# Moving the router's logits and row maxima out of the per-batch routing scratch into spare columns of the constants tile

A Trainium2 kernel in raw Bass, reviewed for correctness before it was run.

## The reference

~~~python
import numpy as np
import jax
import jax.numpy as jnp
def _softmax(x, axis=-1):
    return jax.nn.softmax(x, axis=axis)
def _gelu(x):
    return jax.nn.gelu(x, approximate=True)
def _silu(x):
    return jax.nn.silu(x)
def _sigmoid(x):
    return jax.nn.sigmoid(x)
def _layernorm(x, axis=-1, eps=1e-05):
    m = jnp.mean(x, axis=axis, keepdims=True)
    v = jnp.var(x, axis=axis, keepdims=True)
    return (x - m) / jnp.sqrt(v + eps)
def _scatter_add(tgt, idx, src, axis=0):
    return tgt.at[idx].add(src)
def _segment_sum(src, seg, n):
    return jax.ops.segment_sum(src, seg, n)
kernel_name = 'mk_adaln_d1_jaxref_r8_88c12a'
def setup_inputs(seed: int=0):
    np.random.seed(seed)
    _w = jnp.asarray
    def _L0_attn_setup():
        import math
        import jax, jax.numpy as jnp
        import numpy as np
        B, T, D = (2, 256, 256)
        NH, NKV = (32, 8)
        HD = D // NH
        key = jax.random.key(seed)
        kx, kq, kk, kv, ko = jax.random.split(key, 5)
        s = 1.0 / math.sqrt(D)
        return {'x': jax.random.normal(kx, (B, T, D), dtype=jnp.float32), 'wq': jax.random.normal(kq, (D, NH * HD), dtype=jnp.float32) * s, 'wk': jax.random.normal(kk, (D, NKV * HD), dtype=jnp.float32) * s, 'wv': jax.random.normal(kv, (D, NKV * HD), dtype=jnp.float32) * s, 'wo': jax.random.normal(ko, (NH * HD, D), dtype=jnp.float32) * s}
    _L0_attn_in = _L0_attn_setup()
    def _L0_ffn_setup():
        import jax, jax.numpy as jnp
        import numpy as np
        TOP_K = 4
        key = jax.random.key(seed)
        ks = jax.random.split(key, 8)
        B, S, D, E, H, HS = (2, 256, 256, 16, 128, 512)
        scaled = lambda k, shape, fan: jax.random.normal(k, shape, jnp.float32) * fan ** (-0.5)
        return {'x': jax.random.normal(ks[0], (B, S, D), jnp.float32), 'w_router': scaled(ks[1], (D, E), D), 'we1': scaled(ks[2], (E, D, H), D), 'we3': scaled(ks[3], (E, D, H), D), 'we2': scaled(ks[4], (E, H, D), H), 'ws1': scaled(ks[5], (D, HS), D), 'ws3': scaled(ks[6], (D, HS), D), 'ws2': scaled(ks[7], (HS, D), HS)}
    _L0_ffn_in = _L0_ffn_setup()
    _L0_c = _w((lambda *s: np.random.randn(*s).astype(np.float32) * 0.05)(2, 256))
    _L0_wmod = _w((lambda *s: np.random.randn(*s).astype(np.float32) * 0.05)(256, 6 * 256) * 256 ** (-0.5))
    _d = {'L0_attn_x': _L0_attn_in['x'], 'L0_attn_wq': _L0_attn_in['wq'], 'L0_attn_wk': _L0_attn_in['wk'], 'L0_attn_wv': _L0_attn_in['wv'], 'L0_attn_wo': _L0_attn_in['wo'], 'L0_ffn_w_router': _L0_ffn_in['w_router'], 'L0_ffn_we1': _L0_ffn_in['we1'], 'L0_ffn_we3': _L0_ffn_in['we3'], 'L0_ffn_we2': _L0_ffn_in['we2'], 'L0_ffn_ws1': _L0_ffn_in['ws1'], 'L0_ffn_ws3': _L0_ffn_in['ws3'], 'L0_ffn_ws2': _L0_ffn_in['ws2'], 'L0_c': _L0_c, 'L0_wmod': _L0_wmod}
    _x0 = _d['L0_attn_x']
    _d['L0_attn_x'] = jax.random.normal(jax.random.fold_in(jax.random.key(seed), 1), (2, 1024, 256), dtype=_x0.dtype)
    del _x0
    return _d
def reference(L0_attn_x, L0_attn_wq, L0_attn_wk, L0_attn_wv, L0_attn_wo, L0_ffn_w_router, L0_ffn_we1, L0_ffn_we3, L0_ffn_we2, L0_ffn_ws1, L0_ffn_ws3, L0_ffn_ws2, L0_c, L0_wmod):
    def _L0_attn_ref(x, wq, wk, wv, wo):
        import math
        import jax, jax.numpy as jnp
        import numpy as np
        B, T, D = (2, 256, 256)
        NH, NKV = (32, 8)
        HD = D // NH
        bsz, seqlen, _ = x.shape
        q = (x @ wq).reshape(bsz, seqlen, NH, HD).transpose(0, 2, 1, 3)
        k = (x @ wk).reshape(bsz, seqlen, NKV, HD).transpose(0, 2, 1, 3)
        v = (x @ wv).reshape(bsz, seqlen, NKV, HD).transpose(0, 2, 1, 3)
        rep = NH // NKV
        k = jnp.repeat(k, rep, axis=1)
        v = jnp.repeat(v, rep, axis=1)
        att = jnp.einsum('bhqd,bhkd->bhqk', q.astype(jnp.float32), k.astype(jnp.float32)) / math.sqrt(HD)
        mask = jnp.triu(jnp.ones((seqlen, seqlen), dtype=bool), k=1)
        att = jnp.where(mask[None, None, :, :], -jnp.inf, att)
        att = jax.nn.softmax(att, axis=-1)
        y = jnp.einsum('bhqk,bhkd->bhqd', att, v.astype(jnp.float32)).astype(q.dtype)
        y = y.transpose(0, 2, 1, 3).reshape(bsz, seqlen, NH * HD)
        return y @ wo
    def _L0_ffn_ref(x, w_router, we1, we3, we2, ws1, ws3, ws2):
        import jax, jax.numpy as jnp
        import numpy as np
        TOP_K = 4
        B, S, D = x.shape
        T = B * S
        E = w_router.shape[1]
        xt = x.reshape(T, D)
        probs = jax.nn.softmax(xt @ w_router, axis=-1)
        top_w, top_i = jax.lax.top_k(probs, TOP_K)
        top_w = top_w / jnp.sum(top_w, axis=-1, keepdims=True)
        cw = jnp.zeros((T, E), xt.dtype).at[jnp.arange(T)[:, None], top_i].add(top_w)
        g = jax.nn.silu(jnp.einsum('td,edh->teh', xt, we1)) * jnp.einsum('td,edh->teh', xt, we3)
        g = g * cw[:, :, None]
        moe_out = jnp.einsum('teh,ehd->td', g, we2)
        shared = jax.nn.silu(xt @ ws1) * (xt @ ws3) @ ws2
        k = TOP_K
        out = shared / (k + 1) + moe_out * (k / (k + 1))
        return out.reshape(B, S, D)
    x = L0_attn_x
    mod = (_silu(L0_c) @ L0_wmod).reshape(L0_c.shape[0], 6, 1, -1)
    sa, ca, ga, sb, cb, gb = (mod[:, 0], mod[:, 1], mod[:, 2], mod[:, 3], mod[:, 4], mod[:, 5])
    ga = (2 * (ga >= 0) - 1) * jnp.maximum(jnp.abs(ga), 0.25)
    gb = (2 * (gb >= 0) - 1) * jnp.maximum(jnp.abs(gb), 0.25)
    h = _layernorm(x, axis=-1) * (1 + ca) + sa
    x = x + ga * _L0_attn_ref(h, L0_attn_wq, L0_attn_wk, L0_attn_wv, L0_attn_wo)
    h = _layernorm(x, axis=-1) * (1 + cb) + sb
    x = x + gb * _L0_ffn_ref(h, L0_ffn_w_router, L0_ffn_we1, L0_ffn_we3, L0_ffn_we2, L0_ffn_ws1, L0_ffn_ws3, L0_ffn_ws2)
    return x
_drawn_inputs = setup_inputs
def setup_inputs(seed=0):
    import zlib
    import numpy as np
    out = dict(_drawn_inputs(seed))
    spreads = {}
    factors = {}
    for name, (base, spread) in spreads.items():
        noise = np.random.default_rng([zlib.crc32(name.encode()), seed]).standard_normal(out[name].shape)
        drawn = base * np.exp(spread * noise) if base else spread * noise
        out[name] = jnp.asarray(drawn.astype(out[name].dtype))
    for name, factor in factors.items():
        out[name] = (out[name] * factor).astype(out[name].dtype)
    return out
~~~

## The kernel before

This version failed with a data race:

~~~text
RaceCondition: Single-core race (core 0)
WRITE(scratch) without proper synchronization with prior op WRITE(scratch) which is Activation instruction #466, but this WRITE is only synchronized with Activation instructions through #465.
Prior Instruction I-8182 : ACT Activation wait:S[logits_ready]>=2 out=[dt.float32@scratch_set:[[1536, 128], [1, 128]]] in=[dt.float32@scratch_set:[[1536, 128], [1, 128]], 0, 1, 0] func=ActivationFunctionType.Exp  update:S[logits_exp]++1
Current Instruction I-8184 : ACT Activation wait:S[up_full]>=1 out=[dt.float32@scratch_set:[[1536, 128], [1, 512]]] in=[dt.float32@psum_set:[[4096, 128], [1, 512]], 0, 1, 0] func=ActivationFunctionType.Silu  update:S[silu_done]++1
~~~

Parts that the change does not touch are left out, as marked.

~~~python
import math
from contextlib import ExitStack
import concourse.bass as bass
from concourse import mybir
F32 = mybir.dt.float32
F32R = mybir.dt.float32r
U32 = mybir.dt.uint32
ALU = mybir.AluOpType
ACT = mybir.ActivationFunctionType
AX = mybir.AxisListType
P = 128
B, T, D = 2, 1024, 256
NH, NKV, HD = 32, 8, 8
REP = NH // NKV
DC = D // P
TT = 512
TJ = TT // P
NT = B * T // P
NPASS = B * T // TT
GROUPS = B * NKV
TC = T // P
E, H, HS, TOPK = 16, 128, 512, 4
NS = HS // H
TILES = T * TOPK // P + E - 1
NTILE = B * TILES
ROUTES = TC * TOPK
WCOLS = DC * 2 * H + D
W13 = DC * 2 * H
EPS = 1e-5
SCALE = HD ** -0.5
LEAST = -3.0e38
PROD = 4 * HD
STACK = PROD + 2
SPAN, BEFORE, STEP, LATER = 4, 50, 33, 27
assert SPAN * (P // 2 - PROD) == P
STEPS = [(0, c, c * P) for c in range(TC // 2)] + [(1, c, max(0, c - TC // 2) * P) for c in range(TC)]
NSTEP = len(STEPS)
WIDE = [(P, (0, 2), (0, 4, 2), 0, 0, True), (2 * P, (0, 2), (2, 3, 1), 0, 2, False),
        (2 * P, (0, 2), (1, 2, 1), 0, 0, True), (4 * P, (0, 1), (4, 5, 1), 0, 1, False),
        (4 * P, (0, 1), (3, 4, 1), 0, 0, True), (4 * P, (1, 2), (4, 5, 1), 0, 1, False),
        (4 * P, (1, 2), (3, 4, 1), 0, 0, True), (P, (0, 2), (4, 8, 2), 4, 0, True),
        (2 * P, (0, 2), (6, 7, 1), 4, 2, False), (2 * P, (0, 2), (5, 6, 1), 4, 0, True),
        (4 * P, (0, 1), (7, 8, 1), 4, 0, True), (4 * P, (1, 2), (7, 8, 1), 4, 0, True)]
NARROW = [(hp, hh, i) for i in (5, 6, 7) for hh in range(2) for hp in range(2)]
NPAIR = len(WIDE)
SLOTS = 3
FIRST, AHEAD = 5, 6
NBUF = 3
LAG = 2
assert len(NARROW) == NPAIR and NSTEP == NPAIR and NSTEP % (LAG + 1) == 0
class Chain:
    def __init__(self, eng, sem, start):
        self.eng, self.sem, self.count, self.start = eng, sem, 0, start
    def link(self, ins):
        self.count += 1
        ins.then_inc(self.sem, 1)
        self.eng.wait_ge(self.sem, self.start + self.count)
def block_kernel(nc, x_in, wq_in, wk_in, wv_in, wo_in, wr_in, we1_in, we3_in, we2_in,
                 ws1_in, ws3_in, ws2_in, c_in, wmod_in, out):
    m_dram = nc.dram_tensor("max_rows", (GROUPS, 2, REP * TC, 4, 32), F32, kind="Internal").ap()
    y_dram = nc.dram_tensor("y_sums", (GROUPS, P, T), F32, kind="Internal").ap()
    r_dram = nc.dram_tensor("row_reciprocals", (1, NH, T), F32, kind="Internal").ap()
    x_view = x_in.rearrange("b (n p) d -> p (b n) d", p=P)
    out_view = out.rearrange("b (n p) d -> p (b n) d", p=P)
    whole = ExitStack()
    with whole:
        def sb(stack, name, shape, dt):
            return stack.enter_context(nc.sbuf_tensor(name, shape, dt))
        def sem(name):
            return whole.enter_context(nc.semaphore(name))
        psum = whole.enter_context(nc.psum_tensor("psum", [P, 8, 512], F32))
        bank = [psum[:, i, :] for i in range(8)]
        k_bank = 7
        def xt_bank(n):
            return 4 if n == 2 else 0
        def v_bank(n):
            return 6 if n <= 2 else 7
        x_sb = sb(whole, "x_sb", [P, NT, D], F32)
        w_hi = sb(whole, "w_hi", [P, NS, WCOLS], F32R)
        w_lo = sb(whole, "w_lo", [P, NS, WCOLS], F32R)
        g_rows = sb(whole, "g_rows", [P, 2, B, D], F32)
        xn = sb(whole, "xn", [P, 2, TJ, D], F32)
        posi = sb(whole, "posi", [P, B, ROUTES], U32)
        top_i = sb(whole, "top_i", [P, TC, 8], U32)
        of_tile = sb(whole, "of_tile", [P, NTILE + 2], U32)
        wts = sb(whole, "wts", [P, B, TC, TOPK], F32)
        consts = g_rows[:].rearrange("p g b d -> p (g b d)")
        earlier, ones, lower_e = consts[:, 0:P], consts[:, P:2 * P], consts[:, 2 * P:4 * P].rearrange("p (e f) -> p e f", e=E)
        zeros, iota16, tops, tile_no = consts[:, 4 * P:6 * P], consts[:, 6 * P:6 * P + E], consts[:, 784:792], consts[:, 792:792 + TILES]
        xs = [nc.dram_tensor(f"x_sorted{b}", (TILES * P, D), F32, kind="Internal").ap() for b in range(B)]
        ys = [nc.dram_tensor(f"y_sorted{b}", (TILES * P, D), F32, kind="Internal").ap() for b in range(B)]
        gate = sb(whole, "gate", [P, 2, B, D], F32)
        modc = sb(whole, "modc", [P, B, 2, DC, 2], F32)
        ident = sb(whole, "ident", [P, P], F32)
        wo_sb = sb(whole, "wo_sb", [P, DC, D], F32)
        wr_sb = sb(whole, "wr_sb", [P, DC, E], F32)
        stats = sb(whole, "stats", [P, NT, 6], F32)
        mv = sb(whole, "mv", [P, NT, 2], F32)
        sd = sb(whole, "sd", [P, NT], F32)
        rstd = sb(whole, "rstd", [P, NT], F32)
        def settled(eng):
            eng.sem_inc(passed, 1)
        passed = sem("passed")
        def moments(dve, link, tile):
            settled(dve)
            for j in range(TJ):
                ins = dve.bn_stats(stats[:, tile + j, :], x_sb[:, tile + j, :])
            link(ins)
        def deviations(dve, link, b, sqrt_ready, sqrt_done):
            tiles = slice(b * TC, (b + 1) * TC)
            settled(dve)
            for j in range(b * TC, (b + 1) * TC):
                ins = dve.bn_aggr(mv[:, j, :], stats[:, j, :])
            link(ins)
            dve.tensor_scalar(sd[:, tiles], mv[:, tiles, 1], EPS, None, ALU.add).then_inc(sqrt_ready, 1)
            dve.wait_ge(sqrt_done, b + 1)
            link(dve.reciprocal(rstd[:, tiles], sd[:, tiles]))
        def square_roots(act, b, ready, done):
            tiles = slice(b * TC, (b + 1) * TC)
            act.wait_ge(ready, b + 1)
            act.activation(sd[:, tiles], sd[:, tiles], ACT.Sqrt).then_inc(done, 1)
        def normalise(dve, tile, xn):
            for j in range(TJ):
                ins = dve.tensor_scalar(xn[:, j, :], x_sb[:, tile + j, :], mv[:, tile + j, 0:1],
                                        rstd[:, bass.ds(tile + j, 1)], ALU.subtract, ALU.mult)
            return ins
        lg_ready, lg_exp, hits_s, rank_full, pos_ready, of_tile_s = [sem(n) for n in (
            "logits_ready", "logits_exp", "hits_ready", "rank_full", "pos_ready", "of_tile_ready")]
        zero_out, consts_s = sem("zeros_out"), sem("consts_ready")
        class Routing:
            def __init__(self, b, scratch):
                def part(at, *shape):
                    flat = scratch[:, at:at + math.prod(shape)]
                    if len(shape) == 1:
                        return flat
                    if len(shape) == 2:
                        return flat.rearrange("p (a c) -> p a c", c=shape[1])
                    return flat.rearrange("p (a c d) -> p a c d", c=shape[1], d=shape[2])
                self.b = b
                self.lg, self.top, self.top_f = part(0, TC, E), part(128, TC, 8), part(192, TC, 8)
                self.hit, self.hits, self.over = part(256, TC, TOPK, E), part(768, TC, E), part(896, E, TC)
                self.place, self.before_e = part(1024, TC, E), part(1152, E, E)
                self.lmax, self.wsum, self.tiles, self.first, self.end = [part(1408 + 16 * k, n) for k, n in enumerate((TC, TC, E, E, E))]
                self.at, self.under, self.expert = part(1488, ROUTES), part(256, TILES, E), part(1408, TILES)
            def logits(self, dve, link, psum_logits):
                link(dve.tensor_reduce(out=self.lmax, in_=psum_logits, axis=AX.X, op=ALU.max))
                dve.tensor_tensor(out=self.lg, in0=psum_logits, in1=self.lmax.unsqueeze(2).to_broadcast([P, TC, E]),
                                  op=ALU.subtract).then_inc(lg_ready, 1)
            def best(self, dve, link):
                dve.wait_ge(lg_exp, self.b + 1)
                settled(dve)
                for j in range(TC):
                    ins = dve.max(self.top[:, j, :], self.lg[:, j, :])
                link(ins)
                settled(dve)
                for j in range(TC):
                    ins = dve.max_index(top_i[:, j, :], self.top[:, j, :], self.lg[:, j, :])
                link(ins)
                link(dve.tensor_copy(self.top_f, top_i[:]))
            def chosen(self, dve, link):
                dve.wait_ge(consts_s, 8)
                for r in range(TOPK):
                    ins = dve.tensor_tensor(out=self.hit[:, :, r, :], in0=iota16.unsqueeze(1).to_broadcast([P, TC, E]),
                                            in1=self.top_f[:, :, r:r + 1].to_broadcast([P, TC, E]), op=ALU.is_equal)
                link(ins)
                dve.tensor_reduce(out=self.hits, in_=self.hit.rearrange("p j r e -> p j e r"), axis=AX.X, op=ALU.add)\
                    .then_inc(hits_s, 1)
                link(dve.tensor_reduce(out=self.wsum, in_=self.top[:, :, 0:TOPK], axis=AX.X, op=ALU.add))
                link(dve.reciprocal(self.wsum, self.wsum))
                link(dve.tensor_scalar(self.wsum, self.wsum, float(TOPK), None, ALU.mult))
                link(dve.tensor_tensor(out=wts[:, self.b], in0=self.top[:, :, 0:TOPK],
                                       in1=self.wsum.unsqueeze(2).to_broadcast([P, TC, TOPK]), op=ALU.mult))
            def ranks(self, pe, to):
                hits = self.hits.rearrange("p j e -> p (j e)")
                pe.wait_ge(hits_s, self.b + 1)
                pe.matmul(to[:, 0:P], earlier, hits, start=True, stop=False, skip_group_check=True)
                for k in range(1, TC):
                    pe.matmul(to[:, k * E:P], ones, hits[:, 0:P - k * E], start=False, stop=(k == TC - 1), skip_group_check=True)
                for j in range(TC):
                    last = pe.matmul(to[:, P:P + E], ones, hits[:, j * E:(j + 1) * E], start=(j == 0), stop=(j == TC - 1),
                                     skip_group_check=True)
                last.then_inc(rank_full, 1)
            def firsts(self, dve, link, psum_ranks):
                dve.wait_ge(rank_full, self.b + 1)
                link(dve.tensor_tensor(out=self.over, in0=psum_ranks[:, P:P + E].unsqueeze(2).to_broadcast([P, E, TC]),
                                       in1=tops.unsqueeze(1).to_broadcast([P, E, TC]), op=ALU.is_gt))
                link(dve.tensor_reduce(out=self.tiles, in_=self.over, axis=AX.X, op=ALU.add))
                link(dve.tensor_tensor(out=self.before_e, in0=lower_e, in1=self.tiles.unsqueeze(1).to_broadcast([P, E, E]), op=ALU.mult))
                link(dve.tensor_reduce(out=self.first, in_=self.before_e, axis=AX.X, op=ALU.add))
                link(dve.tensor_tensor(out=self.end, in0=self.first, in1=self.tiles, op=ALU.add))
                link(dve.tensor_scalar(self.first, self.first, float(P), None, ALU.mult))
                link(dve.tensor_tensor(out=self.place, in0=psum_ranks[:, 0:P].rearrange("p (j e) -> p j e", e=E),
                                       in1=self.first.unsqueeze(1).to_broadcast([P, TC, E]), op=ALU.add))
            def places(self, dve, link):
                for r in range(TOPK):
                    ins = dve.tensor_tensor(out=self.hit[:, :, r, :], in0=self.hit[:, :, r, :], in1=self.place, op=ALU.mult)
                link(ins)
                link(dve.tensor_reduce(out=self.at, in_=self.hit.rearrange("p j r e -> p (j r) e"), axis=AX.X, op=ALU.add))
                dve.tensor_copy(posi[:, self.b], self.at).then_inc(pos_ready, 1)
            def experts(self, dve, link):
                dve.wait_ge(pos_ready, self.b + 1)
                link(dve.tensor_tensor(out=self.under, in0=tile_no.unsqueeze(2).to_broadcast([P, TILES, E]),
                                       in1=self.end.unsqueeze(1).to_broadcast([P, TILES, E]), op=ALU.is_ge))
                link(dve.tensor_reduce(out=self.expert, in_=self.under, axis=AX.X, op=ALU.add))
                link(dve.tensor_scalar(self.expert, self.expert, float(E - 1), None, ALU.min))
                dve.tensor_copy(of_tile[:, self.b * TILES:(self.b + 1) * TILES], self.expert).then_inc(of_tile_s, 1)
        attn, pro, core = ExitStack(), ExitStack(), ExitStack()
        KY, KX, KU, KM = 0, T, 2 * T, 2 * T + TT
        qs, km = [None] * NBUF, [None] * NBUF
        probs = [sb(whole, "probs0", [P, REP, TT], F32)]
        for stack, k in ((whole, 0), (whole, 2), (attn, 1)):
            qs[k] = sb(stack, f"qs{k}", [P, REP // 2, T], F32R)
            km[k] = sb(stack, f"km{k}", [P, KM], F32R)
        ks = [sb(attn, f"ks{k}", [P, T], F32R) for k in range(NBUF)]
        h2_hi = [km[0][:, 0:DC * T].rearrange("p (c t) -> p c t", c=DC), qs[0]]
        h2_lo = [km[2][:, 0:DC * T].rearrange("p (c t) -> p c t", c=DC), qs[2]]
        v_aug = sb(attn, "v_aug", [P, GROUPS, TC, 32], F32)
        k_parts = sb(attn, "k_parts_sb", [NKV * HD, 2, 2, TT], F32)
        before = sb(attn, "before", [P, P], F32)
        marks = sb(attn, "marks", [P, P], F32)
        ones_at = sb(attn, "ones_at", [P, 1], F32)
        l_sb = sb(attn, "l_sb", [P, T // 4], F32)
        q_dram = nc.dram_tensor("q_parts", (2, GROUPS, HD, 2, REP // 2, T), F32, kind="Internal").ap()
        k_dram = nc.dram_tensor("k_parts", (GROUPS * HD, 2, KM), F32, kind="Internal").ap()
        K_OUT = [[(KY, 0, TT), (KX, 0, 3 * P), (KX + 3 * P, 0, P), (KU, 0, TT)],
                 [(KY + TT, 0, TT), (KX + TT, 0, 3 * P), (KX + TT + 3 * P, 0, P)]]
        PASS_OUT = [16 * (2 * DC + len(outs)) for outs in K_OUT]
        wq_sb = sb(pro, "wq_sb", [P, DC, NH * HD], F32)
        wk_sb = sb(pro, "wk_sb", [P, DC, NKV * HD], F32)
        wv_sb = sb(pro, "wv_sb", [P, DC, NKV * HD], F32)
        wmod_sb = sb(pro, "wmod_sb", [P, DC, 6 * D], F32)
        c_sb = sb(pro, "c_sb", [P, DC, B], F32)
        c_rep = sb(pro, "c_rep", [P, DC, B, P], F32)
        g_sign = sb(pro, "g_sign", [P, 2, B, D], F32)
        h_t = sb(pro, "h_t", [P, 2, DC, TT], F32)
        q_parts = [w[:].rearrange("p e n -> p (e n)")[:, 0:2 * DC * TT].rearrange("p (a m t) -> p a m t", a=2, m=DC)
                   for w in (w_hi, w_lo)]
        probs += [sb(core, f"probs{k}", [P, REP, TT], F32) for k in range(1, LAG + 1)]
        max_parts = sb(core, "max_parts", [P, 2, REP // 2, TC, SLOTS], F32)
        neg_max = sb(core, "neg_max", [P, REP * TC], F32)
        neg_max_t = sb(core, "neg_max_t", [P, REP * TC], F32)
        neg_parts = sb(core, "neg_parts", [P, 2, REP * TC], F32)
        y_sb = g_sign[:].rearrange("p g b d -> p g (b d)")
        y_t = [h_t[:], v_aug[:, 0:NKV].rearrange("p (a c g) j d -> p a c (g j d)", a=2, c=DC)]
        r_t = xn[:].rearrange("p a j d -> p a (j d)").rearrange("p a (c t) -> p a c t", c=DC)
        l32 = k_parts[0:NH, 0].rearrange("p a t -> p (a t)")
        wo_gated = [wq_sb[:], c_rep[:].rearrange("p c b d -> p c (b d)")]
        xn2 = [xn, probs[0][:].rearrange("p h t -> p (h t)").rearrange("p (a j d) -> p a j d", a=2, j=TJ)]
        h2 = h_t
        route_0 = wmod_sb[:].rearrange("p c n -> p (c n)")[:, 2 * WCOLS:4 * WCOLS]
        pick = sb(core, "pick", [NH, DC, P], F32)
        route = [Routing(0, route_0)]
        w_raw = wmod_sb[:].rearrange("p c n -> p (c n)")[:, 0:2 * WCOLS].rearrange("p (k n) -> p k n", k=2)
        c_in_s, wmod1_s, wmod2_s, wqkv_s, wor_s = sem("c_loaded"), sem("wmod_attn_loaded"), sem("wmod_rest_loaded"), sem("wqkv_loaded"), sem("wo_wr_loaded")
        x_s = [sem(f"x_loaded_{k}") for k in range(2 * B)]
        ident_s, before_s, marks_s, kmark_s = sem("ident_ready"), sem("before_ready"), sem("marks_ready"), sem("km_marked")
        ones_s, q_marked, v_ones, parts_set = sem("ks_ones"), sem("qs_marked"), sem("v_ones"), sem("max_parts_set")
        c_silu, c_repd, gates_read, gate_mm, gate_made = sem("c_silu"), sem("c_repeated"), sem("gates_read"), sem("gate_mm"), sem("gate_made")
        modc_mm, mod_done, d1 = sem("modc_mm"), sem("mod_done"), sem("dve_chain1")
        var1, sqrt1, xn1 = sem("var1_ready"), sem("sqrt1_done"), sem("xn1_ready")
        xt_full, ht_dve, ht_act = sem("xt_full"), sem("ht_by_dve"), sem("ht_by_act")
        q_full, k_full, v_full = sem("q_full"), sem("k_full"), sem("v_full")
        hi_done, lo_done, v_done = sem("qk_high_done"), sem("qk_low_done"), sem("v_done")
        qk_out = [sem(f"qk_out_{n}") for n in range(1, NPASS + 1)]
        stack_in = [sem(f"stacks_loaded_{k}") for k in range(NBUF)]
        ks_in = [sem(f"ks_loaded_{k}") for k in range(NBUF)]
        FIRST_LOADS, LOADS, KS_LOADS = 16 * 8, 16 * 10, 16 * 4
        MODCOLS = [1, 0, 4, 3]
        GATES = (2, 5)
        wmod_view = wmod_in.rearrange("(c p) n -> p c n", p=P)
        QKV = DC + 1
        wide_bank, narrow_bank, sum_bank = 4, 6, 7
        raw_in = [sem(f"raw_loaded_{k}") for k in range(2)]
        y_out = [sem(f"sums_out_{k}") for k in range(2)]
        row_in = [sem(f"max_rows_loaded_{k}") for k in range(NBUF)]
        row_out = sem("max_rows_out")
        wide_full, wide_free = sem("wide_full"), sem("wide_free")
        narrow_full, narrow_free = sem("narrow_full"), sem("narrow_free")
        neg_done, turned, split = sem("neg_max_done"), sem("neg_max_turned"), sem("neg_max_split")
        st_full, p_full, p_masked, pv_done = sem("scores_full"), sem("probs_full"), sem("probs_masked"), sem("pv_done")
        y_done, hi2, lo2 = sem("sums_copied"), sem("w_high_done"), sem("w_low_done")
        NDIAG = TC
        l_in, r_out, l_recip = sem("l_loaded"), sem("r_out"), sem("l_reciprocal")
        l32_in, r32_done, spread, pick_s = [sem(f"l32_loaded_{k}") for k in range(2)], sem("r32_done"), sem("r32_spread"), sem("pick_ready")
        y_in = [sem(f"y_loaded_{k}") for k in range(NPASS)]
        wo_done, yn_pool, yn_dve, att_full = sem("wo_gated_done"), sem("yn_by_pool"), sem("yn_by_dve"), sem("att_full")
        var2, sqrt2, xn2_done = sem("var2_ready"), sem("sqrt2_done"), sem("xn2_done")
        resid, xt2_full, xt2_read = sem("residual_done"), sem("xt2_full"), sem("xt2_read")
        h2_dve, h2_act, hi_dve, hi_act, h2_lo_s, h2_lo1_s = [sem(n) for n in (
            "h2_by_dve", "h2_by_act", "h2_high_by_dve", "h2_high_by_act", "h2_low_done", "h2_low1_done")]
        lg_full = sem("logits_full")
        lg_bank, rank_bank = 6, 7
        O_BANKS, T_BANKS, R_BANKS = (4, 5), ((4, 5), (4, 5), (4, 5), (0, 1)), ((4, 5), (7, 5))
        def sums_in(eng, n):
            b, toks = n // 2, slice(n % 2 * TT, (n % 2 + 1) * TT)
            for m in range(DC):
                src = y_dram[b * NKV + 4 * m:b * NKV + 4 * m + 4, :, toks].rearrange("g (h r) t -> g h r t", r=32)
                eng.dma_start(y_t[b][:, n % 2, m, :], src[:, :, 0:HD, :]).then_inc(y_in[n], 16)
        def recips_in(eng, n):
            toks = slice(n % 2 * TT, (n % 2 + 1) * TT)
            for m in range(DC):
                src = r_dram[0, 16 * m:16 * m + 16, toks].unsqueeze(1).to_broadcast([16, HD, TT])
                eng.dma_start(r_t[:, n, m, :], src).then_inc(y_in[n], 16)
        def load_expert(eng, raw, w1, w3, w2, loaded):
            cols = raw[:, 0:W13].rearrange("p (c w h) -> p c w h", c=DC, w=2)
            eng.dma_start(cols[:, :, 0, :], w1.rearrange("(c p) h -> p c h", p=P)).then_inc(loaded, 16)
            eng.dma_start(cols[:, :, 1, :], w3.rearrange("(c p) h -> p c h", p=P)).then_inc(loaded, 16)
            eng.dma_start(raw[:, W13:WCOLS], w2).then_inc(loaded, 16)
        def load_stacks(eng, group, hp):
            buf, at = group % NBUF, 64 * hp
            for a in range(2):
                rows = slice(at + a * 2 * HD, at + (a + 1) * 2 * HD)
                eng.dma_start(qs[buf][rows].bitcast(F32), q_dram[hp, group]).then_inc(stack_in[buf], 16)
            if group >= NBUF:
                eng.dma_start(qs[buf][at + PROD:at + STACK].bitcast(F32).rearrange("p h (n k) -> p (h n) k", k=P),
                              before[at + PROD:at + STACK, :].unsqueeze(1).to_broadcast([2, REP // 2 * TC, P])).then_inc(stack_in[buf], 16)
            load_keys(eng, group, hp, km, KM, stack_in)
        def load_keys(eng, group, hp, tile, width, loaded):
            buf = group % NBUF
            for a in range(2):
                at = 64 * hp + a * 2 * HD
                k_rows = k_dram[group * HD:(group + 1) * HD, a:a + 1, 0:width].to_broadcast([HD, 2, width])
                eng.dma_start(tile[buf][at:at + 2 * HD, :].bitcast(F32), k_rows).then_inc(loaded[buf], 16)
# ... lines 324 to 329 left out
        with nc.Block() as block:
            @block.sync
            def _(sp):
                def x_load(q):
                    sp.dma_start(x_sb[:, q * TJ:(q + 1) * TJ, :], x_view[:, q * TJ:(q + 1) * TJ, :]).then_inc(x_s[q], 16)
                def wmod_load(first, n, loaded):
                    cols = slice(first * D, (first + n) * D)
                    sp.dma_start(wmod_sb[:, :, cols], wmod_view[:, :, cols]).then_inc(loaded, 16)
                x_load(0)
# ... lines 339 to 348 left out
                def qk_parts_out(n):
# ... lines 350 to 355 left out
                    for m in range(DC):
                        sp.wait_ge(lo_done, QKV * (n - 1) + m + 2)
                        for part in range(2):
                            sp.dma_start(q_dram[m, gs, :, part, :, toks], q_parts[half][:, part, m, :].bitcast(F32))\
                              .then_inc(qk_out[n - 1], 16)
                qk_parts_out(1)
# ... lines 362 to 438 left out
            def _(pool):
# ... lines 440 to 466 left out
                def km_marks(buf):
                    chain.link(pool.memset(km[buf][:].bitcast(F32), 0.0))
                    for first, n0, n1 in ((KX, 1, 4), (KY, 3, 4)):
                        blocks = km[buf][:, first:first + T].rearrange("p (a n k) -> p a n k", a=2, k=P)[:, :, n0:n1, :]
                        pool.tensor_copy(blocks, marks[:].unsqueeze(1).unsqueeze(1).to_broadcast([P, 2, n1 - n0, P]))\
                            .then_inc(kmark_s, 1)
# ... lines 473 to 485 left out
                def routing_constants():
                    chain = Chain(pool, consts_s, 0)
                    chain.link(pool.memset(consts[:, 0:4 * P], 1.0))
                    chain.link(pool.memset(zeros, 0.0))
                    chain.link(pool.affine_select(out=earlier, in_=earlier, compare_op=ALU.is_gt, fill=0.0, base=0,
# ... lines 491 to 498 left out
                for group in range(GROUPS):
                    for s, (half, c, off) in enumerate(STEPS):
                        if c >= half * (TC // 2):
                            pool.wait_ge(p_full, 2 * NSTEP * group + 2 * s + 2)
# ... lines 503 to 517 left out
                        if s == 6 and 2 <= group < 2 + 4 * B:
                            b, part = (group - 2) // 4, (group - 2) % 4
                            at = slice(12 * part, min(12 * part + 12, TILES))
                            pool.dma_start(xs[b].rearrange("(a p) d -> p a d", p=P)[:, at, :],
                                           zeros.unsqueeze(1).to_broadcast([P, at.stop - at.start, D])).then_inc(zero_out, 16)
# ... lines 523 to 539 left out
            def _(act):
# ... lines 541 to 608 left out
                for group in range(GROUPS):
                    for s, (half, c, off) in enumerate(STEPS):
                        if group == GROUPS - 1 and s == 1:
                            square_roots(act, 0, var2, sqrt2)
                        if group == GROUPS - 1 and s == NSTEP - 1:
                            act.wait_ge(lg_ready, 1)
                            act.activation(route[0].lg, route[0].lg, ACT.Exp).then_inc(lg_exp, 1)
                        if NSTEP * group + s > LAG:
                            act.wait_ge(pv_done, NSTEP * group + s - LAG)
# ... lines 618 to 642 left out
            def _(pe):
# ... lines 644 to 746 left out
                def wide(n):
                    group = n // NPAIR
                    w, (h0, h1), tiles, chunk, _, diagonal = WIDE[n % NPAIR]
                    segments = [(hh, i) for hh in range(h0, h1) for i in range(*tiles)]
                    buf = group % NBUF
                    if n % NPAIR == 0:
                        pe.wait_ge(stack_in[buf], FIRST_LOADS + LOADS * (group // NBUF))
                    if n:
                        pe.wait_ge(wide_free, n)
                    for k, (hh, i) in enumerate(segments):
                        key = i * P if w == P else chunk * P
                        if not diagonal:
# ... lines 759 to 839 left out
                def turned_x(n):
# ... lines 841 to 848 left out
                    for c in range(DC):
# ... lines 850 to 854 left out
                        last.then_inc(xt2_full, 1)
                def router(n, tiles):
                    half = (n - 1) % 2
                    if n <= 2:
# ... lines 859 to 861 left out
                    else:
                        pe.wait_ge(h2_act, DC * (n - 2))
                    for j in tiles:
                        tile = (n - 1) * TJ + j
                        for c in range(DC):
                            last = pe.matmul(bank[lg_bank][:, tile * E:(tile + 1) * E],
                                             h2[:, half, c, j * P:(j + 1) * P], wr_sb[:, c, :],
                                             start=(c == 0), stop=(c == DC - 1))
                    if TJ - 1 in tiles:
                        last.then_inc(lg_full, 1)
                def first_batch(group, s):
# ... lines 873 to 914 left out
            def _(dve):
# ... lines 916 to 983 left out
                def wide(n):
                    w, (h0, h1), tiles, _, slot, _ = WIDE[n % NPAIR]
                    dve.wait_ge(wide_full, n + 1)
                    dve.tensor_reduce(out=max_parts[:, :, h0:h1, slice(*tiles), slot],
                                      in_=psum[:, wide_bank:wide_bank + 2, :].rearrange("p a (s w) -> p (a s) w", w=w),
                                      axis=AX.X, op=ALU.max).then_inc(wide_free, 1)
# ... lines 990 to 1026 left out
                for k in range(TC // 2):
                    tiles = slice(2 * k, 2 * k + 2)
                    dve.wait_ge(att_full, k + 1)
                    dve.tensor_tensor(out=x_sb[:, tiles, :], in0=x_sb[:, tiles, :],
                                      in1=bank[O_BANKS[k % 2]].rearrange("p (c d) -> p c d", c=2), op=ALU.add).then_inc(resid, 1)
                    dve.wait_ge(resid, k + 1)
# ... lines 1033 to 1061 left out
                for n in (3, 4):
                    tiles = slice((n - 1) * TJ, n * TJ)
                    dve.wait_ge(att_full, n + 2)
                    dve.tensor_tensor(out=x_sb[:, tiles, :], in0=x_sb[:, tiles, :],
                                      in1=psum[:, 2 * (n - 3):2 * (n - 3) + 2, :].rearrange("p a (c d) -> p (a c) d", c=2),
                                      op=ALU.add).then_inc(resid, 1)
# ... lines 1068 to 1092 left out
        NX, NY, NG = 4, 3, 2
# ... lines 1094 to 1113 left out
        X_BANKS, U_BANKS, G_BANK, RANK_BANK, Y_BANKS = (0, 1), (2, 3), 4, 5, (6, 7)
        AHEAD_T, BEHIND_Y, STORE_LAG = 3, 2, 8
        RANK_AT, FIRST_COMBINE = 14, TILES + 8
        def stored(eng, tiles):
            for k in range(NY):
                eng.wait_ge(y_out_s[k], 16 * len(range(k, tiles, NY)))
        with nc.Block() as block:
            @block.sync
            def _(sp):
                for q in range(E // 4):
                    es = slice(4 * q, 4 * q + 4)
                    for w, src in enumerate((we1_in, we3_in)):
                        for c in range(DC):
                            at = c * 2 * H + w * H
# ... lines 1128 to 1184 left out
            def _(act):
                act.wait_ge(lg_ready, 2)
                act.activation(route[1].lg, route[1].lg, ACT.Exp).then_inc(lg_exp, 1)
                def shared(t):
                    def high(q):
# ... lines 1190 to 1246 left out
            def _(pe):
                def shared(t):
# ... lines 1249 to 1266 left out
                    def down(e):
# ... lines 1268 to 1276 left out
                        for g, w in ((g_hi, w_hi), (g_lo, w_hi), (g_hi, w_lo)):
                            for j in range(TJ):
                                first = e == 0 and g is g_hi and w is w_hi and j % 2 == 0
                                last = pe.matmul(bank[pair + j // 2][:, (j % 2) * D:(j % 2 + 1) * D],
                                                 g[:, j * P:(j + 1) * P], w[:, e, W13:WCOLS], start=first,
                                                 stop=(e == NS - 1 and w is w_lo), skip_group_check=True)
                        last.then_inc(down_done, 1)
# ... lines 1284 to 1299 left out
                def up_rows(k):
                    if k % 4 == 0:
                        some = regs[k % 8:k % 8 + 4]
                        pe.wait_ge(of_tile_s, 1 if k + 4 <= TILES else 2)
                        pe.reg_load(some, of_tile[0:1, k:k + 4])
                        for n, reg in enumerate(some):
                            expert[k + n] = pe.snap(reg, min_val=0, max_val=E - 1)
                    if k == 0:
# ... lines 1308 to 1313 left out
                    n = 0
                    for x, part in ((xh, 0), (xh, 1), (xl, 0)):
                        for c in range(DC):
                            last = pe.matmul(bank[U_BANKS[k % 2]][:, 0:2 * H], x[:, k % 2, c * P:(c + 1) * P],
                                             w_all[:, bass.ds(expert[k], 1), part, c * 2 * H:(c + 1) * 2 * H].rearrange("p a n -> p (a n)"),
                                             start=(n == 0), stop=(n == 5))
                            n += 1
# ... lines 1321 to 1328 left out
                def down_rows(k):
# ... lines 1330 to 1334 left out
                    else:
                        pe.wait_ge(y_dve, k // 2)
                    for n, (g, part) in enumerate(((th, 0), (tl, 0), (th, 1))):
                        last = pe.matmul(bank[Y_BANKS[k % 2]][:, 0:D], g[:, k % 2, :],
                                         w_all[:, bass.ds(expert[k], 1), part, W13:WCOLS].rearrange("p a n -> p (a n)"),
                                         start=(n == 0), stop=(n == 2))
                    last.then_inc(y_full, 1)
# ... lines 1342 to 1357 left out
            def _(dve):
# ... lines 1359 to 1362 left out
                def shared(t):
# ... lines 1364 to 1383 left out
                    for half in range(2):
                        tiles = slice(t * TJ + 2 * half, t * TJ + 2 * half + 2)
                        if 2 * t + half:
                            dve.wait_ge(shared_done, 2 * t + half)
                        dve.tensor_tensor(out=gated, in0=bank[(4, 6)[t % 2] + half][:].rearrange("p (j d) -> p j d", j=2),
                                          in1=gate[:, 1, b:b + 1, :].to_broadcast([P, 2, D]), op=ALU.mult).then_inc(shared_read, 1)
                        dve.wait_ge(shared_read, 2 * t + half + 1)
                        dve.tensor_tensor(out=x_sb[:, tiles, :], in0=x_sb[:, tiles, :], in1=gated, op=ALU.add).then_inc(shared_done, 1)
                def split_x(k):
                    dve.wait_ge(t_read, k + 1)
# ... lines 1394 to 1448 left out
_INS = ["L0_attn_x", "L0_attn_wq", "L0_attn_wk", "L0_attn_wv", "L0_attn_wo", "L0_ffn_w_router", "L0_ffn_we1",
        "L0_ffn_we3", "L0_ffn_we2", "L0_ffn_ws1", "L0_ffn_ws3", "L0_ffn_ws2", "L0_c", "L0_wmod"]
def kernel(**inputs):
# ... lines 1452 to 1457 left out
    for name in _INS:
# ... lines 1459 to 1463 left out
        args.append(nc.dram_tensor(f"in_{name}_dram", a.shape, _mybir.dt.from_np(a.dtype), kind="ExternalInput").ap())
    args.append(nc.dram_tensor("out_0_dram", (B, T, D), _mybir.dt.float32, kind="ExternalOutput").ap())
# ... lines 1466 to 1469 left out
~~~

## The change

The routing of each batch keeps its logits, maxima, top-k and ranking data in one scratch area. For the second batch, that area also serves the shared expert's activations. The change gives the logits and their row maxima a fixed home in unused columns of `g_rows`, beside the routing constants, and both batches use it in turn. The second batch's logits can then be taken from PSUM and exponentiated at once, and they stay intact while the shared expert uses the scratch.

~~~diff
--- before.py
+++ after.py
@@ -86,8 +86,9 @@
         wts = sb(whole, "wts", [P, B, TC, TOPK], F32)
         consts = g_rows[:].rearrange("p g b d -> p (g b d)")
         earlier, ones, lower_e = consts[:, 0:P], consts[:, P:2 * P], consts[:, 2 * P:4 * P].rearrange("p (e f) -> p e f", e=E)
         zeros, iota16, tops, tile_no = consts[:, 4 * P:6 * P], consts[:, 6 * P:6 * P + E], consts[:, 784:792], consts[:, 792:792 + TILES]
+        logits_of, maxima_of = consts[:, 840:840 + TC * E].rearrange("p (j e) -> p j e", e=E), consts[:, 968:968 + TC]
         xs = [nc.dram_tensor(f"x_sorted{b}", (TILES * P, D), F32, kind="Internal").ap() for b in range(B)]
         ys = [nc.dram_tensor(f"y_sorted{b}", (TILES * P, D), F32, kind="Internal").ap() for b in range(B)]
         gate = sb(whole, "gate", [P, 2, B, D], F32)
         modc = sb(whole, "modc", [P, B, 2, DC, 2], F32)
@@ -136,12 +137,13 @@
                     if len(shape) == 2:
                         return flat.rearrange("p (a c) -> p a c", c=shape[1])
                     return flat.rearrange("p (a c d) -> p a c d", c=shape[1], d=shape[2])
                 self.b = b
-                self.lg, self.top, self.top_f = part(0, TC, E), part(128, TC, 8), part(192, TC, 8)
+                self.lg, self.lmax = logits_of, maxima_of
+                self.top, self.top_f = part(128, TC, 8), part(192, TC, 8)
                 self.hit, self.hits, self.over = part(256, TC, TOPK, E), part(768, TC, E), part(896, E, TC)
                 self.place, self.before_e = part(1024, TC, E), part(1152, E, E)
-                self.lmax, self.wsum, self.tiles, self.first, self.end = [part(1408 + 16 * k, n) for k, n in enumerate((TC, TC, E, E, E))]
+                self.wsum, self.tiles, self.first, self.end = [part(1424 + 16 * k, n) for k, n in enumerate((TC, E, E, E))]
                 self.at, self.under, self.expert = part(1488, ROUTES), part(256, TILES, E), part(1408, TILES)
             def logits(self, dve, link, psum_logits):
                 link(dve.tensor_reduce(out=self.lmax, in_=psum_logits, axis=AX.X, op=ALU.max))
                 dve.tensor_tensor(out=self.lg, in0=psum_logits, in1=self.lmax.unsqueeze(2).to_broadcast([P, TC, E]),
~~~

## The check

The check is the build for the chip, then a run in the instruction-level simulator with its race detector on. The run must end, and the outputs must be finite and agree with the reference within bounds. The ways it can end:

A. it passes
B. a data race: two accesses to the same memory (SBUF, PSUM or DRAM) that nothing orders, a PSUM bank conflict among them
C. a semaphore race: a wait that different increments can meet, or an increment or clear that is not ordered with a wait and can change what the wait sees
D. deadlock or hang: instructions wait on each other for ever, whether the build finds the cycle, the simulator stops, or the run times out
E. NaN or inf turns up in an output or on the way
F. wrong values: finite, but they differ from the reference by more than the check allows
G. a read of memory that was never written or still holds another tile's data, or an access out of bounds
H. the build refuses the kernel: no space, an operand or instruction that the hardware rules do not allow, or a check of the builder such as low-precision accumulation
I. the chip stops the program with an error

## The review, before the run

**The race being repaired.** ACT writes Exp into `route[1].lg` at scratch columns 0:128. It then writes a 512-wide Silu over the same columns, waiting only on `up_full`. With `lg` now `logits_of`, the Exp no longer touches scratch, so that pair is gone.

**Space in the constants tile.** `g_rows` has 2·2·256 = 1024 columns. TILES is 32 + 15 = 47, so `tile_no` covers 792:839. `logits_of` takes 840:968 and `maxima_of` takes 968:976. Both fit and overlap no named constant. The visible `routing_constants` memsets stop at column 768, and the `zeros` DMA reads only 512:768.

**Earlier life of those bytes.** Columns 840:976 lie in `g_rows[:, 1, 1, :]`, gate data from the prologue. DVE writes them in `logits`, before the `consts_s` wait in `chosen`, so that wait does not order them. DVE has by then passed `dve.wait_ge(att_full, k + 1)`. PE reaches that point long after the gates were made and pool's masking was consumed, so the order should hold transitively.

**One buffer for two batches.**
- DVE's second write of `lg` follows route 0's `max_index` reads, which end in `link(ins)`. It also follows ACT's first Exp, through `dve.wait_ge(lg_exp, self.b + 1)`.
- `lmax` is read by the subtraction that raises `lg_ready`. ACT waits on that and raises `lg_exp`, and DVE waits on that before it can reach batch 1.
- ACT's second Exp waits for `lg_ready` ≥ 2. The counts are one increment per batch, against waits of 1 and 2.
- Route 0 must be finished before `route[1].logits`. Its other parts live in `route_0`, inside `wmod_sb` on the `pro` stack, which must be released to make room for the second phase's expert weights. So its `best` should belong to the first block. Safe on that reading.

**Scratch layout after the removal.** `wsum`, `tiles`, `first` and `end` start at 1424, 1440, 1456 and 1472, exactly as before. `expert` at 1408:1455 still overlaps `wsum` and `tiles`, but it is written after their last use.

**Shapes and rules.** `logits_of` is [P, 8, 16] and `maxima_of` is [P, 8], as before. Both are fp32 and start at partition 0. No new SBUF is allocated. DVE's subtraction has one PSUM input and one SBUF input. Every byte is written before it is read.

**Least trusted place.** Silu's output still covers scratch columns that `Routing(1, …)` uses: `top` at 128:192, `top_f` at 192:256 and `hit` from 256. If DVE ran `best` and `chosen` for batch 1 before or beside `shared(0)`, the race would come back against those fields.

Two things argue against that. `RANK_AT = 14` and `1 if k + 4 <= TILES else 2` put batch 1's ranking inside the row loop, after `shared(0)`. The change also moves `lmax`, which sat at 1408:1416, outside the reported Silu range. Moving both fields that `logits` writes fits an order in which only `logits` precedes `shared(0)` and everything else follows it. By then DVE has consumed every Silu result of `shared(0)` and `shared(1)`, so ACT's writes for those are ordered before `best`.

The DVE call order is not visible, and the earlier run stopped at the first Silu. Nothing beyond it was proved by that run.

**PSUM.** Logits sit in bank 6, which the shared down projection reuses at t = 1. PE gets there only after DVE work issued behind `logits`, so this is safe if `logits` opens the DVE program.

**Numerics.** Exp, top-4 selection and weight normalisation are unchanged. Only addresses moved.

Chances: A 0.61, B 0.22, C 0.02, D 0.04, E 0.01, F 0.06, G 0.02, H 0.01, I 0.01.

Forecast: A

## The result

The version read memory that it had not written, or went out of bounds.

~~~text
RuntimeError: Attempt to read data for sbuf tensor of_tile (id: 13) accessed memory that's partially uninitialized
~~~

## The repair

A later version passed the same check. Against the failing version:

~~~diff
--- before.py
+++ after.py
@@ -76,19 +76,19 @@
         def v_bank(n):
             return 6 if n <= 2 else 7
         x_sb = sb(whole, "x_sb", [P, NT, D], F32)
         w_hi = sb(whole, "w_hi", [P, NS, WCOLS], F32R)
         w_lo = sb(whole, "w_lo", [P, NS, WCOLS], F32R)
         g_rows = sb(whole, "g_rows", [P, 2, B, D], F32)
         xn = sb(whole, "xn", [P, 2, TJ, D], F32)
         posi = sb(whole, "posi", [P, B, ROUTES], U32)
         top_i = sb(whole, "top_i", [P, TC, 8], U32)
-        of_tile = sb(whole, "of_tile", [P, NTILE + 2], U32)
+        of_tile = sb(whole, "of_tile", [P, NTILE], U32)
         wts = sb(whole, "wts", [P, B, TC, TOPK], F32)
         consts = g_rows[:].rearrange("p g b d -> p (g b d)")
         earlier, ones, lower_e = consts[:, 0:P], consts[:, P:2 * P], consts[:, 2 * P:4 * P].rearrange("p (e f) -> p e f", e=E)
         zeros, iota16, tops, tile_no = consts[:, 4 * P:6 * P], consts[:, 6 * P:6 * P + E], consts[:, 784:792], consts[:, 792:792 + TILES]
         logits_of, maxima_of = consts[:, 840:840 + TC * E].rearrange("p (j e) -> p j e", e=E), consts[:, 968:968 + TC]
         xs = [nc.dram_tensor(f"x_sorted{b}", (TILES * P, D), F32, kind="Internal").ap() for b in range(B)]
         ys = [nc.dram_tensor(f"y_sorted{b}", (TILES * P, D), F32, kind="Internal").ap() for b in range(B)]
         gate = sb(whole, "gate", [P, 2, B, D], F32)
         modc = sb(whole, "modc", [P, B, 2, DC, 2], F32)
@@ -1295,21 +1295,21 @@
                     else:
                         pe.wait_ge(silu_done, 2 * NS)
                     for c in range(DC):
                         last = pe.transpose(bank[X_BANKS[k % 2]][:, c * P:(c + 1) * P], xg[:, k % NX, c * P:(c + 1) * P], ident[:])
                     last.then_inc(t_full, 1)
                 regs = [pe.alloc_register(f"expert{k}") for k in range(8)]
                 expert = {}
                 def up_rows(k):
                     if k % 4 == 0:
-                        some = regs[k % 8:k % 8 + 4]
+                        some = regs[k % 8:k % 8 + min(4, NTILE - k)]
                         pe.wait_ge(of_tile_s, 1 if k + 4 <= TILES else 2)
-                        pe.reg_load(some, of_tile[0:1, k:k + 4])
+                        pe.reg_load(some, of_tile[0:1, k:k + len(some)])
                         for n, reg in enumerate(some):
                             expert[k + n] = pe.snap(reg, min_val=0, max_val=E - 1)
                     if k == 0:
                         pe.wait_ge(w_low, E)
                     pe.wait_ge(x_split, k + 1)
                     if k >= 2:
                         pe.wait_ge(t_mult, k - 1)
                     else:
                         pe.wait_ge(mult_done, 2 * NS)
~~~

## Which parts matter

Each of these was run through the same check:

- only the part of the repair at lines 85 to 85 (from `of_tile = sb(whole, "of_tile", [P, NTILE + 2], U32)`) of the failing version: was refused by the build ("IndexError: slice (Some(92), Some(96), None) for dimension 1 is out of range [0, 94] for [128, 94] /   line 1468, in kernel: block_kernel(nc, *args) /   line 1248, in block_kernel: @block.tensor")
- only the part of the repair at lines 1304 to 1306 (from `some = regs[k % 8:k % 8 + 4]`) of the failing version: passed the check

## Why

**The fault.** Four lines make it, none of them touched by the change.

- The tile is allocated with two spare columns: `of_tile = sb(whole, "of_tile", [P, NTILE + 2], U32)`.
- The only printed writes to it are in `experts`: `dve.tensor_copy(of_tile[:, self.b * TILES:(self.b + 1) * TILES], self.expert)`.
- PE reads it in fours, under `if k % 4 == 0:`, with `pe.reg_load(some, of_tile[0:1, k:k + 4])`.

**The arithmetic.** `TILES` is 1024·4/128 + 16 − 1 = 47, and `NTILE` is 94, so the tile has 96 columns. Batch 0 writes columns 0:47 and batch 1 writes 47:94. Columns 94 and 95 are written by nobody.

The row tiles are k = 0 to 93. The loads fall at k = 0, 4, …, 88, 92. The load at k = 88 takes 88:92. The load at k = 92 takes 92:96, of which 92 and 93 hold expert numbers while 94 and 95 were never written. That is the "partially uninitialized" read of `of_tile` in the message.

This is not an ordering fault. At k = 92 the wait is `pe.wait_ge(of_tile_s, 1 if k + 4 <= TILES else 2)`, which asks for 2, so both batches' writes have landed. Waiting longer would not fill the last two columns.

**Why it appears now.** The lines are the same in the version before the change. That version stopped at the Exp and Silu race in scratch. With the logits and maxima moved, the run got further and reached the load at the end of the row loop. The move into `g_rows` did not cause the fault, and the repaired version keeps it and passes.

**The repair.** The cure is the pair `some = regs[k % 8:k % 8 + min(4, NTILE - k)]` and `pe.reg_load(some, of_tile[0:1, k:k + len(some)])`. For every multiple of 4 up to 88, `min(4, NTILE - k)` is still 4. Only at k = 92 does it become 2, so only that load changes, to columns 92:94. Run alone, with the tile still 96 wide, this part passed.

It cures the fault and does not merely quiet the checker, because the read of the unwritten columns no longer exists. Nothing needed those two values. With the repair `expert[94]` and `expert[95]` are never set in the dictionary, and the kernel still builds and passes, so no line looks them up.

The narrowing to `[P, NTILE]` is tidying. Run alone it was refused by the build: "slice (Some(92), Some(96), None) for dimension 1 is out of range [0, 94]". That refusal shows the same over-long slice from the other side.

**Not settled.** No run shows whether filling columns 94 and 95 would also pass (not run). The tool's message names the tile but not the instruction. The tie to the load at k = 92 rests on the arithmetic, on the refused slice 92:96, and on the passing run in which only the load was shortened.

## On a chip

Probably no wrong result would follow: the load would put whatever SBUF held in those columns into two registers whose values no tile uses, as the passing repair shows by never defining `expert[94]` and `expert[95]`. What `pe.snap(reg, min_val=0, max_val=E - 1)` does at run time with a value outside its range is not shown. This rests on the code and the runs, not on a skill page.

## The review in hindsight

The review missed the fault. The sentence "Every byte is written before it is read." stands in a paragraph about the moved logits and maxima, and nothing in the runs speaks against it there. What is missing is the same check for tiles that the change does not touch, `of_tile` among them. G was given 0.02.

The lines that show the fault were printed. The review worked out that TILES is 47 and even quoted `1 if k + 4 <= TILES else 2`, which stands directly above the load. It used that line only to argue about the order of batch 1's ranking. It did not run `k:k + 4` to the last trip.

Setting 94 beside a step of 4 leaves a remainder of 2, and the `+ 2` in the allocation shows where the last load ends. Looking in the printed lines for who writes those two columns finds only `of_tile[:, self.b * TILES:(self.b + 1) * TILES]`, which ends at 94.

The review did note that the earlier run stopped at the first Silu and that "Nothing beyond it was proved by that run." It applied this only to further races on scratch, and not to untested reads later in the program.

Its arguments about the moved buffers and about `top` and `hit` under Silu are consistent with the repaired version, which keeps that layout and passes.

## What to carry to other kernels

When a repair removes the first failure, the code after that point may never have been run, so check all of it as if it were new. For every load that takes a fixed number of items per trip, work out the last trip: if the count does not divide, the tail reads past the last item. Columns added to make such a slice fit satisfy the bounds check but still need a writer, or the load must be shortened.
